# A change to a kernel

A Trainium2 kernel in raw Bass. Each change is traced through the code before it is run; then its result is given, and at the end why.

## The inputs

From the reference program:

~~~python
kernel_name = 'mk_seq_preln_d1_jaxref_r8_2e1bd5'
_drawn_inputs = setup_inputs
def setup_inputs(seed: int=0):
    np.random.seed(seed)
    _w = jnp.asarray
    def _L0_attn_setup():
        import math
        import jax, jax.numpy as jnp
        import numpy as np
        H = 16
        EPS = 1e-06
        def _rmsnorm(x, w):
            xf = x.astype(jnp.float32)
            y = xf * jax.lax.rsqrt(jnp.mean(xf * xf, axis=-1, keepdims=True) + EPS)
            return (y * w).astype(x.dtype)
        key = jax.random.key(seed)
        ks = jax.random.split(key, 4)
        B, S, D = (4, 192, 256)
        return {'x': jax.random.normal(ks[0], (B, S, D), jnp.float32), 'w_qkv': jax.random.normal(ks[1], (D, 3 * D), jnp.float32) * (1.0 / math.sqrt(D)), 'b_qkv': jnp.zeros((3 * D,), jnp.float32), 'q_ln_w': jnp.ones((D,), jnp.float32), 'k_ln_w': jnp.ones((D,), jnp.float32), 'w_out': jax.random.normal(ks[2], (D, D), jnp.float32) * (1.0 / math.sqrt(D)), 'b_out': jnp.zeros((D,), jnp.float32)}
    _L0_attn_in = _L0_attn_setup()
    def _L0_ffn_setup():
        import jax, jax.numpy as jnp
        import numpy as np
        HIDDEN = 256
        INTER = 688
        LUT_SIZE = 16
        def _ghost_linear(x, idx, lut):
            w = lut[idx]
            return jnp.einsum('bsh,oh->bso', x, w)
        key = jax.random.key(seed)
        k_x, k_lut, k_g, k_u, k_d = jax.random.split(key, 5)
        x = jax.random.normal(k_x, (2, 512, HIDDEN), dtype=jnp.float32)
        lut = jax.random.normal(k_lut, (LUT_SIZE,), dtype=jnp.float32) * 0.02
        gate_idx = jax.random.randint(k_g, (INTER, HIDDEN), 0, LUT_SIZE, dtype=jnp.int32)
        up_idx = jax.random.randint(k_u, (INTER, HIDDEN), 0, LUT_SIZE, dtype=jnp.int32)
        down_idx = jax.random.randint(k_d, (HIDDEN, INTER), 0, LUT_SIZE, dtype=jnp.int32)
        return {'x': x, 'lut': lut, 'gate_idx': gate_idx, 'up_idx': up_idx, 'down_idx': down_idx}
    _L0_ffn_in = _L0_ffn_setup()
    _d = {'L0_attn_x': _L0_attn_in['x'], 'L0_attn_w_qkv': _L0_attn_in['w_qkv'], 'L0_attn_b_qkv': _L0_attn_in['b_qkv'], 'L0_attn_q_ln_w': _L0_attn_in['q_ln_w'], 'L0_attn_k_ln_w': _L0_attn_in['k_ln_w'], 'L0_attn_w_out': _L0_attn_in['w_out'], 'L0_attn_b_out': _L0_attn_in['b_out'], 'L0_ffn_lut': _L0_ffn_in['lut'], 'L0_ffn_gate_idx': _L0_ffn_in['gate_idx'], 'L0_ffn_up_idx': _L0_ffn_in['up_idx'], 'L0_ffn_down_idx': _L0_ffn_in['down_idx']}
    _x0 = _d['L0_attn_x']
    _d['L0_attn_x'] = jax.random.normal(jax.random.fold_in(jax.random.key(seed), 1), (4, 1024, 256), dtype=_x0.dtype)
    del _x0
    return _d
def setup_inputs(seed=0):
    import zlib
    import numpy as np
    out = dict(_drawn_inputs(seed))
    spreads = {'L0_attn_b_qkv': (0.0, 0.1),
     'L0_attn_q_ln_w': (1.0, 0.6),
     'L0_attn_k_ln_w': (1.0, 0.587),
     'L0_attn_b_out': (0.0, 0.1)}
    factors = {}
    for name, (base, spread) in spreads.items():
        noise = np.random.default_rng([zlib.crc32(name.encode()), seed]).standard_normal(out[name].shape)
        drawn = base * np.exp(spread * noise) if base else spread * noise
        out[name] = jnp.asarray(drawn.astype(out[name].dtype))
    for name, factor in factors.items():
        out[name] = (out[name] * factor).astype(out[name].dtype)
    return out
~~~

## The kernel

This version passes the check below. Parts that the changes do not touch are left out, as marked.

~~~python
import struct
from contextlib import ExitStack
import concourse.bass as bass
from concourse import mybir
F32 = mybir.dt.float32
F32R = mybir.dt.float32r
BF16 = mybir.dt.bfloat16
I32 = mybir.dt.int32
ALU = mybir.AluOpType
ACT = mybir.ActivationFunctionType
AX_X = mybir.AxisListType.X
P = 128
BANK = 512
MASKED = -1.0e30
LEAST = -3.0e38
TWO_ONES = struct.unpack("<f", struct.pack("<I", 0x3F803F80))[0]
class Tally:
    def __init__(self, eng):
        self.eng, self.seen = eng, {}
    def __call__(self, sem, by=1):
        name = sem.name
        self.seen[name] = (sem, self.seen.get(name, (sem, 0))[1] + by)
        return self.seen[name][1]
    def count(self, sem):
        return self.seen.get(sem.name, (sem, 0))[1]
    def settle(self):
        self.eng.drain()
        for sem, n in self.seen.values():
            self.eng.sem_inc(sem, -n)
        self.seen = {}
def layer_kernel(nc, x, w_qkv, b_qkv, q_ln_w, k_ln_w, w_out, b_out, lut, gate_idx, up_idx, down_idx, out):
    B, S, D = x.shape
    H = 16
    HD = D // H
    INTER = gate_idx.shape[0]
    NLUT = lut.shape[0]
    KD = D // P
    RT = S // P
    GH = 4
    NG = H // GH
    QC = 256
    NQC = S // QC
    NTERM = 6
    Q_PART = [0, 0, 0, 1, 1, 2]
    K_PART = [0, 1, 2, 0, 1, 0]
    KROWS = NTERM * HD
    SROWS = KROWS + 3
    OC = (INTER + P - 1) // P
    OCP = OC * P
    LAST = INTER - (OC - 1) * P
    WCOLS = 2 * KD * OCP + OC * D
    UP0, DOWN0 = KD * OCP, 2 * KD * OCP
# ... lines 53 to 55 left out
    CH = 512
    NCHUNK = B * S // CH
    TC = CH // P
    UNITS = [(qc, kt) for qc in range(NQC) for kt in range(2 * qc + 2)]
    NU = len(UNITS)
# ... lines 61 to 79 left out
    FILL_LEAD = 6
# ... lines 81 to 88 left out
    for t in range(RT):
        STEPS.append([("X", t)] + ([("T", t - 2)] if t >= 2 else []))
        STEPS.append([("Q", t)])
        STEPS.append([("K", t)] + ([("R", t - 1)] if t >= 1 else []))
    STEPS += [[("T", RT - 2)], [("R", RT - 1)], [], [("T", RT - 1)]]
    STATS_UNITS = [2, 3, 4, 5]
    EARLY_V = 2
    LUT_UNITS = [l for l in range(NU) if not is_diag((l + 1) % NU)]
    assert len(LUT_UNITS) * NG == NLUT * LUTB
    TAIL = [("C", NG - 1, NQC - 1), ("OT", 3), ("OP", 6), ("OP", 7)]
    def place_jobs(carry, nxt):
        jobs = {u: [] for u in range(NG * NU)}
        if carry:
            for u, job in zip([0, 2, 5, 7], TAIL, strict=True):
                jobs[u].append(job + ("before",))
        for g in range(NG):
            for l, qc in CHUNK_END.items():
                u = NU * g + l + (4 if qc == NQC - 2 else 3)
                if u < NG * NU:
                    jobs[u].append(("C", g, qc))
# ... lines 109 to 115 stand in the diff
        for t, u in zip(range(EARLY_V, RT), [1, 3, 6, 8, 14, 15], strict=True):
            jobs[u].append(("V", t))
        g0 = (NG - 1) * NU
        for u, job in [(5, ("OT", 0)), (6, ("OP", 0)), (7, ("OP", 1)), (9, ("OT", 1)), (10, ("OP", 2)),
                       (11, ("OP", 3)), (16, ("OT", 2)), (17, ("OP", 4)), (18, ("OP", 5))]:
            jobs[g0 + u].append(job)
        if nxt:
            jobs[g0 + 13].append(("V", 0))
            jobs[g0 + 19].append(("V", 1))
        return jobs
    NRING = 3
    def turns(uses):
        return {use: i % NRING for i, use in enumerate(uses)}
# ... lines 129 to 135 left out
    with ExitStack() as ctx:
        def sb(name, shape, dt=F32):
            return ctx.enter_context(nc.sbuf_tensor(name, shape, dt))
        def sem(name):
            return ctx.enter_context(nc.semaphore(name))
        ident = sb("ident", [P, P])
        identb = sb("identb", [P, P], BF16)
# ... lines 143 to 160 left out
        probs = sb("probs", [P, 2, GH, QC])
        maxj = sb("maxj", [P, NRING, BANK], BF16)
        mdiag = sb("mdiag", [P, GH * RT])
        mfull = sb("mfull", [P, GH * RT])
# ... lines 165 to 168 left out
        oT = sb("oT", [P, 2, QC])
        rden = sb("rden", [P, 2, 2, GH])
        attn = sb("attn", [P, RT, D])
# ... lines 172 to 174 left out
        idxT = sb("idxT", [P, WCOLS], BF16)
        wlook = sb("wlook", [P, WCOLS])
        picked = sb("picked", [P, 2, BANK])
        with ExitStack() as attention:
            def sba(name, shape, dt=F32):
                return attention.enter_context(nc.sbuf_tensor(name, shape, dt))
# ... lines 181 to 183 left out
            parts = sba("parts", [P, 3, 4, S], BF16)
            rest = sba("rest", [P, 2, BANK])
            qs = [sba(f"qs{g}", [P, GH, S], BF16) for g in range(NG)]
            ks = [sba(f"ks{g}", [P, GH, S], BF16) for g in range(NG)]
            vaug = sba("vaug", [P, RT, H, 32])
# ... lines 189 to 194 left out
        parts_dram = nc.dram_tensor("parts_scratch", (3, 4, P, S), BF16, kind="Internal").ap()
        x2_dram = nc.dram_tensor("x2_scratch", (B * S, D), F32, kind="Internal").ap()
        sc = ctx.enter_context(nc.psum_tensor("sc", [P, 2, GH, QC], F32))
        mx = ctx.enter_context(nc.psum_tensor("mx", [P, 2, BANK], F32))
        ov = ctx.enter_context(nc.psum_tensor("ov", [P, BANK], F32))
        ms = ctx.enter_context(nc.psum_tensor("ms", [P, BANK], F32))
        scf = sc[:].rearrange("p a h q -> p (a h q)")
        PROLOGUE = [ms[:, :]] + [scf[:, BANK * i:BANK * (i + 1)] for i in range(3)]
        RING = [ms[:, :], mx[:, 0, :], mx[:, 1, :]]
        class Banks:
            def __init__(self):
                self.turn, self.turns = 0, None
            def of(self, *use):
                if self.turns is None:
                    k = self.turn % len(PROLOGUE)
                    self.turn += 1
                    return k, PROLOGUE[k]
                k = self.turns[use]
                return k, RING[k]
# ... lines 214 to 220 stand in the diff
        bank_free = [sem(f"bank_free{i}") for i in range(4)]
        misc_act, misc_dve = sem("misc_act"), sem("misc_dve")
        var_ready, rstd_ready = sem("var_ready"), sem("rstd_ready")
        ss_ready, rs_ready, qkn_ready = sem("ss_ready"), sem("rs_ready"), sem("qkn_ready")
        p1_ready, r1_ready, p2_ready, rest_free = sem("p1_ready"), sem("r1_ready"), sem("p2_ready"), sem("rest_free")
        parts_ready, parts_stored = sem("parts_ready"), sem("parts_stored")
        stack_ready = [sem(f"stack_ready{g}") for g in range(NG)]
# ... lines 228 to 238 left out
        dve_self, pool_self = sem("dve_self"), sem("pool_self")
# ... lines 240 to 249 left out
        x_flat = x.rearrange("b s d -> (b s) d")
        out_flat = out.rearrange("b s d -> (b s) d")
        x2f = xin[:, :, :].rearrange("p (c t) d -> p c t d", c=2)
        silu = probs[:, :, :, :].rearrange("p a h q -> p a (h q)")[:, :, 0:CH]
# ... lines 254 to 264 stand in the diff
        TB = [ov[:, :], ms[:, :]]
        block = ctx.enter_context(nc.Block())
        @block.sync
        def _(sp):
            n = Tally(sp)
            sp.dma_start(bias_row[:, 0:3 * D], b_qkv.partition_broadcast(3)).then_inc(bias_in, 16)
            sp.dma_start(bias_row[:, 3 * D:], b_out.partition_broadcast(3)).then_inc(bias_in, 16)
            sp.dma_start(xin[:, :, :], x_rows[0]).then_inc(x_in, 16)
            sp.dma_start(wqkv[:, :, :], w_qkv.rearrange("(k p) n -> p k n", p=P)).then_inc(weights_in, 16)
            sp.wait_ge(bias_cut_ready, 1)
            for i in range(3):
                sp.dma_start(bias[i:i + 1, :], bias_cut[i:i + 1, i, :]).then_inc(bias_placed, 16)
            sp.dma_start(lnw[:, 0:D], q_ln_w.partition_broadcast(P)).then_inc(consts_in, 16)
# ... lines 278 to 290 stand in the diff
                    for j, part in enumerate(terms):
                        sp.dma_start(dst[HD * j:HD * (j + 1), :, :],
                                     parts_dram[part, half, p0:p0 + GH * HD, :].rearrange("(h d) s -> d h s", h=GH)
                                     ).then_inc(stack_ready[g], 16)
            def shift(g):
                sp.wait_ge(mcutT_ready, n(mcutT_ready))
                for i in range(3):
                    sp.dma_start(qs[g][KROWS + i:KROWS + i + 1, :, :].rearrange("p h (t n) -> p (h t) n", n=P),
                                 mcutT[32 * i:32 * (i + 1), :]).then_inc(shift_ready, 16)
            def x2_out(r0, t):
# ... lines 301 to 308 stand in the diff
            def body(b, carry, nxt):
                if nxt:
                    sp.wait_ge(xin_used, n(xin_used))
                    sp.dma_start(xin[:, :, :], x_rows[b + 1]).then_inc(x_in, 16)
                sp.wait_ge(stack_free, n(stack_free))
                stack(NG - 1)
                if carry:
                    for t in (RT - 2, RT - 1):
# ... lines 317 to 327 stand in the diff
                    sp.wait_ge(stack_free, n(stack_free))
                    stack(1)
                    sp.wait_ge(stack_free, n(stack_free))
                    stack(2)
                else:
                    sp.wait_ge(stack_free, n(stack_free, NG - 1))
                r0 = b * S
                for t in range(2):
                    sp.dma_start(xres[:, t, :], x_flat[bass.ds(r0 + t * P, P), :]).then_inc(xres_in[t], 16)
                for t in range(RT - 2 if nxt else RT):
                    if t == 4 and nxt:
                        shift(0)
                    x2_out(r0, t)
                    if t + 2 < RT:
                        sp.dma_start(xres[:, t % 2, :],
                                     x_flat[bass.ds(r0 + (t + 2) * P, P), :]).then_inc(xres_in[t % 2], 16)
# ... lines 344 to 349 left out
            for c in range(2):
                sp.wait_ge(f_x2_used, n(f_x2_used))
# ... lines 352 to 354 left out
            def ffn_pair(i, more):
                for c in range(2):
                    r0 = (2 * i + c) * CH
                    for t in range(TC):
                        sp.wait_ge(f_out_ready, n(f_out_ready))
                        sp.dma_start(out_flat[bass.ds(r0 + t * P, P), :], yt[:, t % 2, :]).then_inc(f_stored[t % 2], 16)
                    if more:
                        sp.wait_ge(f_x2_used, n(f_x2_used))
# ... lines 363 to 369 left out
        def _(pool):
            n = Tally(pool)
            nc.gpsimd.memset(ident[:, :], 0.0).then_inc(pool_self, 1)
            pool.wait_ge(pool_self, 1)
            nc.gpsimd.affine_select(out=ident[:, :], in_=ident[:, :], compare_op=ALU.not_equal, fill=1.0, base=0,
                                    pattern=[[-1, P]], channel_multiplier=1).then_inc(pool_self, 1)
            pool.wait_ge(pool_self, 2)
            nc.gpsimd.tensor_copy(identb[:, :], ident[:, :])
            nc.gpsimd.memset(causal[:, :], 0.0).then_inc(pool_self, 1)
            pool.wait_ge(pool_self, 3)
# ... lines 380 to 384 left out
            def last_part(t):
                pool.wait_ge(p2_ready, n(p2_ready))
                r = rest[:, t % 2, :].rearrange("p (a r) -> p a r", a=4)
# ... lines 388 to 394 stand in the diff
                nc.gpsimd.tensor_tensor(rstd[:, 0:m], var[:, 0:m], minus_half[:, 0:m], ALU.pow).then_inc(rstd_ready, 1)
            def roots_of_qk(t):
                pool.wait_ge(ss_ready, n(ss_ready))
                nc.gpsimd.tensor_scalar(sse[:, t % 2, :], ss[:, t % 2, :], D * 1e-6, None, ALU.add).then_inc(pool_self, 1)
                pool.wait_ge(pool_self, n(pool_self))
# ... lines 400 to 405 stand in the diff
                    if kind == "K":
# ... lines 407 to 415 stand in the diff
                jobs = place_jobs(carry, nxt)
                step = 0
                for u in range(NG * NU):
                    l = u % NU
                    if is_diag(l):
                        pool.wait_ge(exp_diag, n(exp_diag))
                        p = probs[:, u % 2, :, 0:P]
                        nc.gpsimd.affine_select(out=p, in_=p, compare_op=ALU.is_ge, fill=0.0, base=0,
                                                pattern=[[0, GH], [1, P]], channel_multiplier=-1).then_inc(masked, 1)
                    for job in jobs.get(u - 2, []):
                        if job[0] == "T":
                            last_part(job[1])
                    for job in jobs.get(u - 1, []):
                        if job[0] == "K":
                            roots_of_qk(job[1])
                    if nxt and u == STATS_UNITS[-1] + 1:
                        roots_of_rows(RT)
# ... lines 433 to 452 left out
        def _(act):
            n = Tally(act)
            def x_part(t):
                act.wait_ge(misc_act, n(misc_act))
                k, m = banks.of("X", t)
                nc.scalar.copy(xnT[:, :, t * P:(t + 1) * P],
                               m[:, 0:D].rearrange("p (k r) -> p k r", k=KD)).then_inc(bank_free[k], 1)
# ... lines 460 to 464 left out
            def qk_part(i, t):
                act.wait_ge(misc_act, n(misc_act))
                k, m = banks.of("QK"[i], t)
                nc.scalar.copy(qkraw[:, t % 2, i * D:(i + 1) * D], m[:, 0:D])
                last = nc.scalar.activation(sqj[:, i, :], m[:, 0:D], ACT.Square, accum_out=ss[:, t % 2, i:i + 1])
                if i == 0:
                    last.then_inc(bank_free[k], 1)
                else:
                    last.then_inc(ss_ready, 1)
                    act.drain().then_inc(bank_free[k], 1)
            def t_part(t):
                act.wait_ge(misc_act, n(misc_act))
                k, m = banks.of("T", t)
                nc.scalar.copy(parts[:, 0, :, t * P:(t + 1) * P],
                               m.rearrange("p (a r) -> p a r", a=4)).then_inc(p1_ready, 1)
            def second_part(t):
                act.wait_ge(r1_ready, n(r1_ready))
# ... lines 482 to 496 stand in the diff
                    if kind == "X":
                        x_part(t)
                    elif kind in "QK":
                        qk_part("QK".index(kind), t)
                    elif kind == "T":
                        t_part(t)
                for kind, t in STEPS[i - 1] if i else []:
# ... lines 504 to 511 stand in the diff
                v_part(t)
            n.settle()
            def body(b, carry, nxt):
                jobs = place_jobs(carry, nxt)
                banks.turns = BODY_TURNS[carry, nxt]
                def out_chunk(u):
                    act.wait_ge(av_done, u + 1)
                    c = u // NU * NQC + CHUNK_END[u % NU]
                    nc.scalar.copy(oT[:, c % 2, :], ov[:, 0:QC]).then_inc(oT_ready, 1)
                def job_part(job):
# ... lines 522 to 530 left out
                    elif kind == "OT":
                        act.wait_ge(misc_act, n(misc_act))
                        k, m = banks.of(*job)
                        nc.scalar.copy(attnT[:, :, :, :].rearrange("p t k r -> p (t k r)"), m).then_inc(bank_free[k], 1)
# ... lines 535 to 561 left out
            def x_high(c, p):
                act.wait_ge(f_tr_ready, n(f_tr_ready))
                nc.scalar.copy(xTh[:, c, :, 2 * p * P:2 * (p + 1) * P].rearrange("p k (t r) -> p t k r", t=2),
                               TB[p].rearrange("p (t k r) -> p t k r", t=2, k=KD)).then_inc(f_xhi_ready, 1)
            act.wait_ge(lut_done, 1)
            act.wait_ge(stacks_read, 1)
            nc.scalar.copy(whi[:, :], wlook[:, :]).then_inc(f_w_hi, 1)
# ... lines 569 to 571 left out
            def ffn_pair(more):
                for c in range(2):
                    for oc in range(OC):
                        act.wait_ge(f_gu_ready, n(f_gu_ready))
                        nc.scalar.activation(silu[:, oc % 2, :], GB[oc % 2], ACT.Silu).then_inc(f_silu_ready, 1)
                        if oc in (2, 4) and (more or c == 0):
                            x_high(1 - c, oc // 2 - 1)
# ... lines 579 to 582 left out
        @block.vector
        def _(dve):
            n = Tally(dve)
            def own():
                nc.vector.engine_nop().then_inc(dve_self, 1)
                dve.wait_ge(dve_self, n(dve_self))
            def signal(s):
# ... lines 590 to 595 stand in the diff
            nc.vector.tensor_tensor(bias_rest[:, :], bias_row[:, :], bias_cut[:, 0, :], ALU.subtract)
            own()
            nc.vector.tensor_copy(bias_cut[:, 1, :], bias_rest[:, :])
            own()
            nc.vector.tensor_tensor(bias_cut[:, 2, :], bias_rest[:, :], bias_cut[:, 1, :],
                                    ALU.subtract).then_inc(bias_cut_ready, 1)
            def rows_var(m):
                own()
                for t in range(m):
                    nc.vector.bn_aggr(mv[:, t, :], stats[:, t, :])
                own()
# ... lines 607 to 623 left out
            def qk_norm(t):
                dve.wait_ge(rs_ready, n(rs_ready))
                for i in range(2):
                    last = nc.vector.scalar_tensor_tensor(
                        out=qkn[:, i * D:(i + 1) * D], in0=qkraw[:, t % 2, i * D:(i + 1) * D],
                        scalar=rs[:, t % 2, i:i + 1], in1=lnw[:, i * D:(i + 1) * D], op0=ALU.mult, op1=ALU.mult)
                last.then_inc(qkn_ready, 1)
            def t_part(t):
# ... lines 632 to 634 left out
                nc.vector.tensor_tensor(rest[:, t % 2, :].rearrange("p (a r) -> p a r", a=4),
                                        m.rearrange("p (a r) -> p a r", a=4),
                                        parts[:, 0, :, t * P:(t + 1) * P], ALU.subtract).then_inc(bank_free[k], 1)
                signal(r1_ready)
            def fill_part(group, f):
# ... lines 640 to 642 left out
                for qt, k0, w, col, diag in pieces:
                    src = m[:, col:col + w]
                    at = slice(h * RT + qt, h * RT + qt + 1)
                    if diag:
                        last = nc.vector.tensor_tensor_reduce(
                            out=maxj[:, k, col:col + w], in0=src, in1=causal[:, BANK - w:], scale=1.0, scalar=LEAST,
                            op0=ALU.add, op1=ALU.max, accum_out=mdiag[:, at])
                    else:
                        last = nc.vector.reduce_max(mfull[:, at], src, AX_X)
                last.then_inc(bank_free[k], 1)
# ... lines 653 to 666 left out
            def n_part(group):
# ... lines 668 to 670 left out
                signal(mcutT_ready)
            dve.sem_inc(xn_free, 2)
            dve.sem_inc(rest_free, 2)
            for i in range(RT // 2):
# ... lines 675 to 678 left out
            nc.vector.tensor_scalar(lnw[:, 0:D], lnw[:, 0:D], float(D ** 0.5) / float(HD ** 0.5), None, ALU.mult)
            nc.vector.tensor_scalar(lnw[:, D:], lnw[:, D:], float(D ** 0.5), None, ALU.mult)
            own()
            for step in STEPS:
# ... lines 683 to 688 stand in the diff
                        t_part(t)
# ... lines 690 to 722 stand in the diff
            cut_maxima()
            n_part(0)
            for f in EARLY:
                fill_part(1, f)
            dve.sem_inc(picked_free, 2)
            for i in range(2):
                dve.sem_inc(x2_stored[i], 16)
            n.settle()
            def body(b, carry, nxt):
                jobs = place_jobs(carry, nxt)
                banks.turns = BODY_TURNS[carry, nxt]
                step = 0
                def job_part(job):
# ... lines 736 to 742 left out
                    elif kind == "C":
# ... lines 744 to 749 left out
                        nc.vector.tensor_tensor(
                            attn[:, 2 * qc:2 * qc + 2, g * GH * HD:(g + 1) * GH * HD].rearrange("p t (h c) -> p t h c", h=GH),
                            o[:, :, :, 0:HD], rden[:, qc % 2, :, :].unsqueeze(3).broadcast_to([P, 2, GH, HD]),
                            ALU.mult).then_inc(bank_free[k], 1)
                    elif kind == "OP":
# ... lines 755 to 761 left out
                        signal(x2_ready)
                for u in range(NG * NU):
                    g, l = divmod(u, NU)
                    for job in jobs[u - 1] if u else []:
                        job_part(job)
                    for group, f in fills_of(u, nxt):
                        fill_part(group, f)
                    if l == CUT_UNIT and (nxt or g < NG - 1):
# ... lines 770 to 776 stand in the diff
                        i, j = step % LUTB, step // LUTB
                        dve.wait_ge(picked_free, n(picked_free))
                        nc.vector.tensor_scalar(picked[:, step % 2, :], idxT[:, bass.ds((b * LUTB + i) * BANK, BANK)],
# ... lines 780 to 782 left out
                for job in jobs[NG * NU - 1] + ([] if nxt else TAIL):
# ... lines 784 to 792 left out
            signal(stacks_read)
# ... lines 794 to 804 left out
            def x_low(c, p):
                dve.wait_ge(f_xhi_ready, n(f_xhi_ready))
                cols = slice(2 * p * P, 2 * (p + 1) * P)
# ... lines 808 to 811 left out
            for i in range(2):
                dve.sem_inc(f_stored[i], 16)
# ... lines 814 to 816 left out
            nc.vector.tensor_tensor(wlo[:, :], wlook[:, :], whi[:, :].bitcast(F32), ALU.subtract).then_inc(f_w_ready, 1)
# ... lines 818 to 852 left out
        def _(pe):
# ... lines 854 to 863 left out
            def transpose_rows(t):
                m = take("X", t)
                pe.wait_ge(xn_ready, n(xn_ready))
                for h in range(KD):
                    last = nc.tensor.transpose(m[:, h * P:(h + 1) * P], xn[:, t % 2, h * P:(h + 1) * P], ident[:, :])
                last.then_inc(misc_act, 1)
            def project(kind, t):
                m = take(kind, t)
                c0 = "QKV".index(kind) * D
                nc.tensor.matmul(m[:, 0:D], ones3[:, :], bias[:, c0:c0 + D], start=True, stop=False)
                for h in range(KD):
                    last = nc.tensor.matmul(m[:, 0:D], xnT[:, h, t * P:(t + 1) * P], wqkv[:, h, c0:c0 + D],
                                            start=False, stop=h == KD - 1)
                    if kind == "Q" and h == 0:
                        last.then_inc(xn_free, 1)
                last.then_inc(misc_act, 1)
# ... lines 880 to 882 left out
            def transpose_qk(t):
                m = take("T", t)
                pe.wait_ge(qkn_ready, n(qkn_ready))
                for a in range(4):
                    last = nc.tensor.transpose(m[:, a * P:(a + 1) * P], qkn[:, a * P:(a + 1) * P], ident[:, :])
                last.then_inc(misc_act, 1)
            def fill(group, f):
# ... lines 890 to 892 left out
                for qt, k0, w, col, _ in pieces:
                    last = nc.tensor.matmul(m[:, col:col + w], qs[g][0:KROWS, h, qt * P:(qt + 1) * P],
                                            ks[g][0:KROWS, h, k0:k0 + w], start=True, stop=True)
                last.then_inc(fill_ready, 1)
            def transpose_maxima(group):
                m = take("N", group)
                pe.wait_ge(mcut_ready, n(mcut_ready))
                nc.tensor.transpose(m[0:96, 0:P // 2].bitcast(BF16), mcut[:, :, :].rearrange("p a c -> p (a c)"),
                                    identb[:, :]).then_inc(misc_dve, 1)
            def scores(g, l, u):
                qc, kt = UNITS[l]
                w = width(l)
                q0 = (qc + 1) * QC - w
                if l == 0:
                    pe.wait_ge(shift_ready, n(shift_ready, 48))
                for h in range(GH):
                    last = nc.tensor.matmul(sc[:, u % 2, h, 0:w], ks[g][0:SROWS, h, kt * P:(kt + 1) * P],
                                            qs[g][0:SROWS, h, q0:q0 + w], start=True, stop=True)
                last.then_inc(sc_ready, 1)
            for k in range(4):
                pe.sem_inc(bank_free[k], 1)
# ... lines 914 to 923 left out
                        project("K", t)
                    elif kind == "T":
                        transpose_qk(t)
# ... lines 927 to 945 stand in the diff
                fill(0, f)
            transpose_maxima(0)
            for t in range(EARLY_V):
                project("V", t)
# ... lines 950 to 958 stand in the diff
                banks.turns = BODY_TURNS[carry, nxt]
                total = NG * NU
                def job_part(job):
# ... lines 962 to 970 left out
                    elif kind == "T":
                        if job[1] == 0:
                            pe.wait_ge(stack_ready[NG - 1], n(stack_ready[NG - 1], 2 * NTERM * 16))
# ... lines 974 to 976 left out
                    elif kind == "C":
# ... lines 978 to 981 left out
                        for i in range(2):
                            last = nc.tensor.transpose(m[:, i * P:(i + 1) * P],
                                                       oT[:, (g * NQC + qc) % 2, i * P:(i + 1) * P], ident[:, :])
                        last.then_inc(misc_dve, 1)
                    elif kind == "OT":
                        evacuated("C", NG - 1, *job[1:])
                        m = take(*job)
                        for i in range(2):
                            for k in range(KD):
                                last = nc.tensor.transpose(m[:, (i * KD + k) * P:(i * KD + k + 1) * P],
                                                           attn[:, 2 * job[1] + i, k * P:(k + 1) * P], ident[:, :])
                        last.then_inc(misc_act, 1)
                    elif kind == "OP":
# ... lines 995 to 997 left out
                        for k in range(KD):
                            last = nc.tensor.matmul(m[:, 0:D], attnT[:, job[1] % 2, k, :], wout[:, k, :],
                                                    start=False, stop=k == KD - 1)
                        last.then_inc(misc_dve, 1)
                for u in range(total):
                    g, l = divmod(u, NU)
                    fills = fills_of(u, nxt)
                    def some_fills(k):
                        for _ in range(min(k, len(fills))):
                            group, f = fills.pop(0)
                            if f == 0 and group != NG - 1 or (group, f) == (NG - 1, 0) and not nxt:
                                pe.wait_ge(stack_ready[group % NG], n(stack_ready[group % NG], 2 * NTERM * 16))
# ... lines 1010 to 1012 left out
                    if is_diag(l):
                        pe.sem_inc(exp_diag, 1)
# ... lines 1015 to 1029 left out
                    for h in range(GH):
                        last = nc.tensor.matmul(ov[32 * h:32 * (h + 1), QC - w:QC],
                                                vaug[:, kt, g * GH + h, :], probs[:, u % 2, h, 0:w],
                                                start=kt == 0, stop=kt == 2 * qc + 1)
                        if h == 0 and l == NU - 3:
                            last.then_inc(stack_free, 1)
                    last.then_inc(av_done, 1)
# ... lines 1037 to 1048 left out
            def transpose_pair(c, p):
                for i in range(2):
                    t = 2 * p + i
                    pe.wait_ge(f_xn_ready, n(f_xn_ready))
                    for k in range(KD):
                        last = nc.tensor.transpose(TB[p][:, (i * KD + k) * P:(i * KD + k + 1) * P],
                                                   xnf[:, t, k * P:(k + 1) * P], ident[:, :])
                last.then_inc(f_tr_ready, 1)
# ... lines 1057 to 1060 left out
            pe.sem_inc(f_gu_free, 2)
            pe.sem_inc(f_y_free, 2)
# ... lines 1063 to 1065 left out
            def ffn_pair(more):
                for c in range(2):
                    ahead = more or c == 0
                    for oc in range(OC):
                        pe.wait_ge(f_gu_free, n(f_gu_free))
                        for col0, dst in ((0, GB[oc % 2]), (UP0, UB[oc % 2])):
                            terms = [(k, wh, xh) for k in range(KD) for wh, xh in ((1, 1), (0, 1), (1, 0))]
                            for i, (k, wh, xh) in enumerate(terms):
                                last = nc.tensor.matmul(dst, weight(col0 + k * OCP + oc * P, P, wh), (xTh if xh else xTl)[:, c, k, :],
                                                        start=i == 0, stop=i == len(terms) - 1)
                        last.then_inc(f_gu_ready, 1)
                        if ahead and oc in (1, 3):
                            transpose_pair(1 - c, oc // 2)
                    for p in range(TC // 2):
                        for pieces in (range(OC - 1), range(OC - 1, OC)):
                            for i in range(2):
# ... lines 1082 to 1084 left out
                                for oc in pieces:
                                    if t == 0:
                                        pe.wait_ge(f_h_ready, n(f_h_ready))
                                    for j, (hh, wh) in enumerate(((1, 1), (0, 1), (1, 0))):
                                        last = nc.tensor.matmul(YB[i][:, 0:D], (hhi if hh else hlo)[:, oc, t * P:(t + 1) * P],
                                                                weight(DOWN0 + oc * D, D, wh), start=oc == 0 and j == 0,
                                                                stop=oc == OC - 1 and j == 2)
                                if OC - 1 in pieces:
                                    last.then_inc(f_y_ready, 1)
# ... lines 1094 to 1101 left out
def kernel(**inputs):
# ... lines 1103 to 1108 left out
    for name in _INS:
        a = _np.ascontiguousarray(inputs[name])
        arrays[f"in_{name}_dram"] = a
        args.append(nc.dram_tensor(f"in_{name}_dram", a.shape, _mybir.dt.from_np(a.dtype), kind="ExternalInput").ap())
    shape = inputs['L0_attn_x'].shape
    args.append(nc.dram_tensor("out_0_dram", shape, _mybir.dt.float32, kind="ExternalOutput").ap())
# ... lines 1115 to 1117 left out
~~~

## The check

Each version is built for the chip and then run in the instruction-level simulator with its race detector on. The run must end, and the outputs must be finite and agree with the reference within bounds. A version can fail by a data race, a semaphore race, a deadlock, NaN or inf, wrong values, a read of memory that it has not written, or a refusal by the build. The simulator fills memory that was never written with NaN and refuses most reads of bytes that still belong to an earlier tile.

## Change 1, to the kernel above

~~~diff
--- before.py
+++ after.py
@@ -109,7 +109,7 @@
             if g < NG - 1 or nxt:
                 jobs[NU * g + CUT_UNIT + 1].append(("N", (g + 1) % NG))
         if nxt:
-            free = [u for u in range(STATS_UNITS[-1] + 4, 3 * NU - FILL_LEAD - 7) if not jobs[u]]
+            free = [u for u in range(STATS_UNITS[-1] + 2, 3 * NU - FILL_LEAD - 7) if not jobs[u]]
             for u, step in zip(free, STEPS, strict=False):
                 jobs[u] += step
             assert len(free) >= len(STEPS)
@@ -214,7 +214,7 @@
         bias_in, consts_in, weights_in, x_in = sem("bias_in"), sem("consts_in"), sem("weights_in"), sem("x_in")
         bias_cut_ready, bias_placed, made = sem("bias_cut_ready"), sem("bias_placed"), sem("made")
         vaug_made = sem("vaug_made")
-        idx_in, idx_used = [sem("idx_in0"), sem("idx_in1")], sem("idx_used")
+        idx_in, idx_read = sem("idx_in"), sem("idx_read")
         idx_cast, idx_bank, idx_bank_free = sem("idx_cast"), sem("idx_bank"), sem("idx_bank_free")
         xin_used = sem("xin_used")
         xn_ready, xn_free = sem("xn_ready"), sem("xn_free")
@@ -254,11 +254,23 @@
         hf = xnT[:, :, 0:CH]
         yt = x2t
         xnf = attn[:, 0:TC, :]
-        idx_i = probs[:, :, :, :].rearrange("p a h q -> p a (h q)").bitcast(I32)
+        idx_i = wlook[:, :].bitcast(I32)
+        idx_gu = idx_i[:, 0:2 * OC * D].rearrange("p (g c d) -> p g c d", g=2, c=OC)
+        idx_down = idx_i[:, 2 * OC * D:2 * OC * D + KD * INTER].rearrange("p (h n) -> p h n", h=KD)
+        idx_gub = probs[:, :, :, :].rearrange("p a h q -> p (a h q)").bitcast(BF16)[:, 0:2 * OC * D].rearrange("p (g c d) -> p g c d", g=2, c=OC)
+        idx_downb = attn[:, :, :].rearrange("p t d -> p (t d)").bitcast(BF16)[:, 0:KD * INTER].rearrange("p (h n) -> p h n", h=KD)
+        IDX_BANKS = []
+        for i in range(2):
+            for k in range(KD):
+                IDX_BANKS.append((P, (i * KD + k) * OCP, INTER,
+                                  [idx_gub[0:min(P, INTER - c * P), i, c, k * P:(k + 1) * P] for c in range(OC)]))
+        for c0, c1 in ((0, 4), (4, OC - 1), (OC - 1, OC)):
+            rows = min(P, INTER - c0 * P)
+            IDX_BANKS.append((rows, DOWN0 + c0 * D, (c1 - c0) * D,
+                              [idx_downb[:, h, c * P:c * P + rows] for c in range(c0, c1) for h in range(KD)]))
         bias_row = attn[0:3, 0:4, :].rearrange("p a d -> p (a d)")
         bias_rest = attn[0:3, 4:8, :].rearrange("p a d -> p (a d)")
         bias_cut = parts[0:3, :, 0, :]
-        idx_bf = oT[:, :, :].rearrange("p a q -> p (a q)").bitcast(BF16)
         GB = [scf[:, 0:BANK], scf[:, BANK:2 * BANK]]
         UB = [scf[:, 2 * BANK:3 * BANK], scf[:, 3 * BANK:4 * BANK]]
         YB = [mx[:, 0, :], mx[:, 1, :]]
@@ -278,13 +290,14 @@
             sp.dma_start(lnw[:, D:], k_ln_w.partition_broadcast(P)).then_inc(consts_in, 16)
             sp.dma_start(wout[:, :, :], w_out.rearrange("(k p) n -> p k n", p=P)).then_inc(weights_in, 16)
             sp.dma_start(lut_sb[:, :], lut.partition_broadcast(P)).then_inc(consts_in, 16)
-            def parts_out(half):
-                sp.wait_ge(parts_ready, n(parts_ready))
-                cols = slice(half * S // 2, (half + 1) * S // 2)
-                sp.dma_start(parts_dram[:, :, :, cols].rearrange("i a p s -> p i a s"),
-                             parts[:, :, :, cols]).then_inc(parts_stored, 16)
-                if half == 1:
-                    sp.wait_ge(parts_stored, n(parts_stored, 32))
+            def parts_out(quarters):
+                for i in quarters:
+                    sp.wait_ge(parts_ready, n(parts_ready))
+                    cols = slice(i * S // 4, (i + 1) * S // 4)
+                    sp.dma_start(parts_dram[:, :, :, cols].rearrange("i a p s -> p i a s"),
+                                 parts[:, :, :, cols]).then_inc(parts_stored, 16)
+                if 3 in quarters:
+                    sp.wait_ge(parts_stored, n(parts_stored, 4 * 16))
             def stack(g):
                 p0 = (g % 2) * (GH * HD)
                 for dst, half, terms in ((qs[g], g // 2, Q_PART), (ks[g], 2 + g // 2, K_PART)):
@@ -301,8 +314,7 @@
                 sp.wait_ge(x2_ready, n(x2_ready))
                 sp.dma_start(x2_dram[bass.ds(r0 + t * P, P), :], x2t[:, t % 2, :]).then_inc(x2_stored[t % 2], 16)
             sp.sem_inc(stack_free, 1)
-            parts_out(0)
-            parts_out(1)
+            parts_out(range(4))
             for g in range(NG - 1):
                 stack(g)
             shift(0)
@@ -317,11 +329,11 @@
                         x2_out((b - 1) * S, t)
                 shift(1)
                 if nxt:
-                    parts_out(0)
+                    parts_out((0, 1))
                 shift(2)
                 if nxt:
                     sp.wait_ge(stack_free, n(stack_free))
-                    parts_out(1)
+                    parts_out((2, 3))
                     stack(0)
                 shift(3)
                 if nxt:
@@ -388,7 +400,7 @@
                 cols = slice(t * P, (t + 1) * P)
                 nc.gpsimd.tensor_tensor(parts[:, 2, :, cols], r, parts[:, 1, :, cols],
                                         ALU.subtract).then_inc(rest_free, 1)
-                if t % (RT // 2) == RT // 2 - 1:
+                if t % 2 == 1:
                     pool.drain().then_inc(parts_ready, 1)
             def roots_of_rows(m):
                 pool.wait_ge(var_ready, n(var_ready))
@@ -400,6 +412,9 @@
                 nc.gpsimd.tensor_tensor(rs[:, t % 2, :], sse[:, t % 2, :], minus_half[:, 0:2],
                                         ALU.pow).then_inc(rs_ready, 1)
             pool.sem_inc(pool_self, -3)
+            nc.gpsimd.memset(vaug[:, :, :, :].rearrange("p t h c -> p (t h c)"), 0.0).then_inc(pool_self, 1)
+            pool.wait_ge(pool_self, n(pool_self))
+            nc.gpsimd.memset(vaug[:, :, :, HD:HD + 1], 1.0).then_inc(vaug_made, 1)
             roots_of_rows(RT)
             for step in STEPS:
                 for kind, t in step:
@@ -407,9 +422,7 @@
                         roots_of_qk(t)
                     elif kind == "T":
                         last_part(t)
-            nc.gpsimd.memset(vaug[:, :, :, :].rearrange("p t h c -> p (t h c)"), 0.0).then_inc(pool_self, 1)
-            pool.wait_ge(pool_self, n(pool_self))
-            nc.gpsimd.memset(vaug[:, :, :, HD:HD + 1], 1.0).then_inc(vaug_made, 1)
+            pool.wait_ge(idx_read, 1)
             nc.gpsimd.memset(wlook[:, :], 0.0)
             n.settle()
             def body(b, carry, nxt):
@@ -482,15 +495,11 @@
                 nc.scalar.copy(parts[:, 1, :, t * P:(t + 1) * P],
                                rest[:, t % 2, :].rearrange("p (a r) -> p a r", a=4)).then_inc(p2_ready, 1)
             banks = Banks()
-            IDX = [(src, oc * P, min(P, INTER - oc * P), D) for src in (gate_idx, up_idx) for oc in range(OC)]
-            IDX += [(down_idx, hb * P, P, INTER) for hb in range(KD)]
-            def load_indices(m):
-                src, r0, rows, wide = IDX[m]
-                if m >= 2:
-                    act.wait_ge(idx_used, n(idx_used))
-                act.dma_start(idx_i[0:rows, m % 2, 0:wide], src[r0:r0 + rows, :]).then_inc(idx_in[m % 2], 16)
-            load_indices(0)
-            load_indices(1)
+            full = (OC - 1) * P
+            for i, src in enumerate((gate_idx, up_idx)):
+                act.dma_start(idx_gu[:, i, 0:OC - 1, :], src[0:full, :].rearrange("(c p) d -> p c d", p=P)).then_inc(idx_in, 16)
+                act.dma_start(idx_gu[0:LAST, i, OC - 1, :], src[full:, :]).then_inc(idx_in, 16)
+            act.dma_start(idx_down[:, :, :], down_idx.rearrange("(h p) n -> p h n", p=P)).then_inc(idx_in, 16)
             act.wait_ge(made, 1)
             for i, step in enumerate(STEPS):
                 for kind, t in step:
@@ -504,8 +513,15 @@
                     if kind == "T":
                         second_part(t)
             second_part(RT - 1)
-            for m in range(2, len(IDX)):
-                load_indices(m)
+            act.wait_ge(idx_in, 5 * 16)
+            for i in range(2):
+                nc.scalar.copy(idx_gub[:, i, 0:OC - 1, :], idx_gu[:, i, 0:OC - 1, :])
+                nc.scalar.copy(idx_gub[0:LAST, i, OC - 1, :], idx_gu[0:LAST, i, OC - 1, :])
+            nc.scalar.copy(idx_downb[:, :, :], idx_down[:, :, :]).then_inc(idx_cast, 1)
+            for seq, (rows, c0, cols, _) in enumerate(IDX_BANKS):
+                act.wait_ge(idx_bank, seq + 1)
+                nc.scalar.copy(idxT[0:rows, c0:c0 + cols],
+                               PROLOGUE[seq % 4].bitcast(BF16)[0:rows, 0:cols]).then_inc(idx_bank_free, 1)
             act.wait_ge(vaug_made, 1)
             banks.turns = START_TURNS
             for t in range(EARLY_V):
@@ -590,6 +606,10 @@
                 nc.vector.engine_nop().then_inc(s, 1)
             banks = Banks()
             nc.vector.memset(ones3[:, :], 1.0)
+            nc.vector.memset(mfull[:, :], LEAST)
+            for c in [k * OCP for k in range(2 * KD)]:
+                nc.vector.memset(idxT[:, c + INTER:c + OCP], -1.0)
+            nc.vector.memset(idxT[:, DOWN0 + (OC - 1) * D:], -1.0)
             dve.wait_ge(bias_in, 16 * 2)
             nc.vector.tensor_copy(bias_cut[:, 0, :], bias_row[:, :])
             own()
@@ -683,6 +703,8 @@
                 for kind, t in step:
                     if kind == "X" and 0 < t < RT - 1:
                         norm_tile(t + 1)
+                        if t <= NG:
+                            nc.vector.memset(ks[t - 1][KROWS:SROWS, :, :].rearrange("p h s -> p (h s)").bitcast(F32), TWO_ONES)
                     if kind == "R":
                         qk_norm(t)
                     elif kind == "T":
@@ -690,33 +712,6 @@
                     else:
                         banks.of(kind, t)
             n.settle()
-            nc.vector.memset(mfull[:, :], LEAST)
-            for g in range(NG):
-                nc.vector.memset(ks[g][KROWS:SROWS, :, :].rearrange("p h s -> p (h s)").bitcast(F32), TWO_ONES)
-            for c in [k * OCP for k in range(2 * KD)]:
-                nc.vector.memset(idxT[:, c + INTER:c + OCP], -1.0)
-            nc.vector.memset(idxT[:, DOWN0 + (OC - 1) * D:], -1.0)
-            own()
-            IDX = []
-            for src_col in (0, UP0):
-                for oc in range(OC):
-                    rows = P if oc < OC - 1 else LAST
-                    IDX.append((rows, [(src_col + k * OCP + oc * P, rows, P, k) for k in range(KD)]))
-            for hb in range(KD):
-                IDX.append((P, [(DOWN0 + oc * D + hb * P, P, P if oc < OC - 1 else LAST, oc) for oc in range(OC)]))
-            seq = 0
-            for m, (rows, blocks) in enumerate(IDX):
-                wide = INTER if m >= 2 * OC else D
-                dve.wait_ge(idx_in[m % 2], n(idx_in[m % 2], 16))
-                nc.vector.tensor_copy(idx_bf[0:rows, 0:wide], idx_i[0:rows, m % 2, 0:wide]).then_inc(idx_cast, 1)
-                if m + 2 < len(IDX):
-                    signal(idx_used)
-                for col, cols, prt, k in blocks:
-                    seq += 1
-                    dve.wait_ge(idx_bank, seq)
-                    last = nc.vector.tensor_copy(idxT[0:prt, col:col + cols],
-                                                 PROLOGUE[seq % 2][0:prt, 0:cols // 2].bitcast(BF16))
-                    last.then_inc(idx_bank_free, 1)
             banks.turns = START_TURNS
             for f in range(NF):
                 fill_part(0, f)
@@ -770,7 +765,8 @@
                         cut_maxima()
                     if nxt and u in STATS_UNITS:
                         batch_stats(STATS_UNITS.index(u))
-                    for job in jobs.get(u + 1, []):
+                    soon = STATS_UNITS[-1] + 1
+                    for job in [job for v in range(NG * NU) if max(v - 2, soon) == u for job in jobs[v]]:
                         if job[0] == "X":
                             norm_tile(job[1])
                     if nxt and l in LUT_UNITS:
@@ -927,19 +923,18 @@
             for job in (("Q", RT - 1), ("K", RT - 1), ("T", RT - 2), ("T", RT - 1)):
                 evacuated(*job)
             n.settle()
-            seq = 0
-            for m in range(2 * OC + KD):
-                pe.wait_ge(idx_cast, m + 1)
-                blocks = KD if m < 2 * OC else OC
-                rows = LAST if m < 2 * OC and m % OC == OC - 1 else P
-                for kb in range(blocks):
-                    cols = LAST if m >= 2 * OC and kb == OC - 1 else P
-                    if seq >= 2:
-                        pe.wait_ge(idx_bank_free, seq - 1)
-                    seq += 1
-                    nc.tensor.transpose(PROLOGUE[seq % 2][0:cols, 0:rows // 2].bitcast(BF16),
-                                        idx_bf[0:rows, kb * P:kb * P + cols], identb[0:rows, 0:rows]).then_inc(idx_bank, 1)
-            pe.wait_ge(idx_bank_free, seq)
+            pe.wait_ge(idx_cast, 1)
+            pe.sem_inc(idx_read, 1)
+            for seq, (rows, _, _, blocks) in enumerate(IDX_BANKS):
+                if seq >= 4:
+                    pe.wait_ge(idx_bank_free, seq - 3)
+                m, col = PROLOGUE[seq % 4].bitcast(BF16), 0
+                for block in blocks:
+                    last = nc.tensor.transpose(m[0:rows, col:col + block.shape[0]], block,
+                                               identb[0:block.shape[0], 0:block.shape[0]])
+                    col += block.shape[0]
+                last.then_inc(idx_bank, 1)
+            pe.wait_ge(idx_bank_free, len(IDX_BANKS))
             pe.wait_ge(stack_ready[0], n(stack_ready[0], 2 * NTERM * 16))
             banks.turns = START_TURNS
             for f in range(NF):
@@ -950,9 +945,10 @@
             pe.wait_ge(stack_ready[1], n(stack_ready[1], 2 * NTERM * 16))
             for f in EARLY:
                 fill(1, f)
+                if f == 2:
+                    scores(0, 0, 0)
+                    scores(0, 1, 1)
             evacuated("V", EARLY_V - 1)
-            scores(0, 0, 0)
-            scores(0, 1, 1)
             n.settle()
             def body(b, carry, nxt):
                 jobs = place_jobs(carry, nxt)
~~~

### Trace

1. Hunks in order.
 - `free` starts at `STATS_UNITS[-1] + 2` = 7 instead of 9.
 - Semaphores: one `idx_in`, and `idx_read` replaces `idx_used`.
 - Index staging moves to `wlook` (int32), `probs` and `attn` (bf16), and `IDX_BANKS` is added.
 - `parts_out` goes by quarters, and `parts_ready` is raised at every odd t.
 - Pool: the `vaug` memsets move forward, and the `wlook` memset waits on `idx_read`.
 - ACT: five index DMAs, casts, and copies out of four PSUM banks.
 - DVE: memsets of `mfull`, the `idxT` padding and the `ks` rows move forward, and the index loop goes.
 - DVE: `norm_tile` runs at unit `max(v-2, 6)`.
 - PE: seven banks of transposes, and the first scores move inside the `EARLY` loop.

2. Sizes. INTER=688 gives OC=6, OCP=768, LAST=48, KD=2. WCOLS = 3072 + 1536 = 4608. `idx_i` uses 3072 + 1376 = 4448, inside `wlook`. `idx_gub` needs 3072 bf16 and `probs` holds 4096. `idx_downb` needs 1376 bf16, that is 688 fp32 columns of `attn`'s 2048. All fit.

3. Layout of `IDX_BANKS`. Gate with i=0, k=0: blocks of 128 rows five times and then 48, so 688 bf16 columns of a 1024-column bank, copied to `idxT[:, 0:688]`. The removed code put block (k, oc) at `k*OCP + oc*P`, the same place. i=1 starts at 2*768 = 1536 = UP0. Down, c0=0: eight blocks give 1024 columns, exactly 2 KiB, ordered c then h, equal to `DOWN0 + oc*D + hb*P`. c0=4 gives 128 rows and 256 columns; c0=5 gives 48 rows and 256 columns. Each run is even and starts on a 4-byte boundary, which is the form in which the Trainium skill's PSUM page says a 2-byte transpose lands each element correctly. The input partitions match `identb[0:block.shape[0], ...]`. The values are right.

4. Is every staged byte written before it is read? For c=5 the DMA and cast write rows 0:48, and the transpose reads `0:min(P, 48)`. Down uses all 128 rows. `act.wait_ge(idx_in, 5 * 16)` waits for the total of exactly five DMAs, so partial counts cannot mislead it. The casts on ACT are int32 to bf16 with values 0..15, exact in both. The skill does not list int32 as forbidden on ScalarE, whose computation is fp32.

5. Order of casts and transposes. The last cast raises `idx_cast`, and ScalarE's queue is strict FIFO, so the earlier casts precede it. PE waits for 1, then increments `idx_read`, and only then does Pool clear `wlook`. Every read of the int32 data is therefore closed. The transposes read `probs` and `attn`, not `wlook`.

6. Bank handshake. PE fills seq 0..3 freely. At seq=4 it waits `idx_bank_free` >= 1, which frees bank 0; at seq=6, >= 3, which frees bank 2. ACT waits `idx_bank` >= seq+1. At the end PE waits 7. Before the loop, `evacuated` for Q7, K7, T6 and T7 covers all four prologue banks. ACT reads one bank while PE writes others. No collision and no cycle.

7. Could `attn` staging meet the bias rows? `bias_row` is attn tiles 0..3 on three partitions. DVE's last read of it precedes `bias_cut_ready`; SP then places `bias`, PE projects with it, and ACT waits `misc_act` long before the cast. `probs` has no earlier prologue user on the printed lines. The first exp on ACT comes after ACT's wait for `idx_bank` = 7, and DVE's first `attn` write after the staging lies behind fills that PE issues after the transposes. Closed both ways.

8. `idxT` writers. DVE sets -1 in the padding and in all of the last down block, and ACT then overwrites rows 0:48 of that block. An `own()` stands between the memset and `bias_cut_ready`, and the chain of step 7 reaches ACT. DVE reads `idxT` in the body: ACT raises `idx_bank_free`, PE waits 7, then its fills raise `fill_ready`, on which DVE's fills depend. The removed local `own()` leaves no gap.

9. `ks` rows. The memset runs for t=1,2,3,4, giving ks[0..3], rows 96:99. The stack DMAs write rows 0:96 only. Later DVE signals such as `r1_ready` and the chain through parts to the stacks precede PE's scores. `mfull` is likewise set many `own()` calls before `reduce_max` writes it.

10. Pool. After `pool.sem_inc(pool_self, -3)` the memset raises it to 1 and `n(pool_self)` is 1; the later `roots_of_qk` waits count on from there. The second `vaug` memset follows the wait and raises `vaug_made`, which ACT takes before its V copies. The skill's warning that Pool instructions in sequence are not a barrier is about different Q7 cores; here the wait orders two writes of the same partitions.

11. Quarters. T=1,3,5,7 raise `parts_ready` four times, each after `pool.drain()`. SP waits 1,2,3,4, storing columns 0:256 to 768:1024. `parts_stored` must reach 64 before stacking. In the body the calls are (0,1) and (2,3), and only the second contains 3, so `n(parts_stored, 64)` is again the batch's full total. Does the first quarter overwrite `parts_dram` while `stack(NG - 1)` reads it? T(0) on PE waits for that group's `stack_ready`, and `parts_ready` comes behind it. Closed.

12. Schedule. NU=20. Without a carry, X(0) sits at unit 7; with a carry, 7 holds OP 7, and 8 appears to hold the chunk-end job (`CHUNK_END` is left out), so 9 is first again. For v=7, `max(5, 6)` = 6; v=9 gives 7; a middle v=20 gives 18. Each X is handled once. At unit 6 DVE waits for the roots Pool computes at its unit 6, which need `batch_stats` of unit 5. The index entries for units 6 to 9 are non-diagonal, so Pool has no mask to wait for at 6. PE takes `xn` at unit 7. Buffer `xn[t % 2]` needs Q(t-2), at least five steps before X(t), so v-2 is still behind it.

13. Do the earlier X steps overwrite `xnT` still needed by V? V(2..7) run at 1,3,6,8,14,15. X(2) is seven free slots in, at 13 or later, after V(2) at 1; X(5) to X(7) come after unit 21. V(0) and V(1) were done earlier. PE order plus `misc_act` protects each tile.

14. Moved scores. They write `sc`, whose prologue banks were released in step 6. `scores(0,0,0)` waits `shift_ready` 48; SP's `shift(0)` needs DVE's `n_part(0)`, which needs `transpose_maxima(0)`, already issued. DVE handles that before the EARLY fills, so PE's pause creates no cycle. Whether `EARLY` contains 2 is on a line left out; nothing printed contradicts it. `evacuated("V", ...)` keeps its place after the fills, ahead of the body.

15. Forecast: no fault follows from the printed lines. The riskiest new access is Pool's clear of `wlook` over freshly cast indices, closed by `pool.wait_ge(idx_read, 1)` behind `pe.wait_ge(idx_cast, 1)`. The residual risks are the hidden `EARLY` list and the shifted job schedule. A pass is expected.

Verdict before the run: it passes the check (chance of passing: 83 in 100).

### Result

The version passed the check.

## Why change 1 passed

A near version deadlocked:

~~~text
DeadlockException: Deadlock detected!
simulate(): machine quiescent with 54 timeline(s) still parked — deadlock:
  core 0 I-1819: parked on SemWait { wait: SyncWait { sync_type: semaphore, id: 120, ant_name: Some("misc_act"), wait_mode: sem_ge_imm, wait_value: Some(6), wait_reg: None }, receive_overhead_ns: 8 }
  core 0 I-271: parked on SemWait { wait: SyncWait { sync_type: semaphore, id: 140, ant_name: Some("mcutT_ready"), wait_mode: sem_ge_imm, wait_value: Some(1), wait_reg: None }, receive_overhead_ns: 0 }
[cut]
~~~

From that version to this one:

~~~diff
--- before.py
+++ after.py
@@ -766,5 +766,6 @@
                     if nxt and u in STATS_UNITS:
                         batch_stats(STATS_UNITS.index(u))
-                    for job in jobs.get(u + (1 if u < STATS_UNITS[-1] + 3 else 2), []):
+                    soon = STATS_UNITS[-1] + 1
+                    for job in [job for v in range(NG * NU) if max(v - 2, soon) == u for job in jobs[v]]:
                         if job[0] == "X":
                             norm_tile(job[1])
~~~

The easiest thing to break was the pairing of each X job with one `norm_tile`. In a body with `carry`, `TAIL` takes units 0, 2, 5 and 7, and V(5) takes unit 8. The V jobs are placed only after `free` is computed; its first entry is 9, taking the left-out `CHUNK_END` to put a chunk-end job at 8 and, like `CUT_UNIT`, none at 9, and X(0) sits at 9.

In the near version, `u + (1 if u < STATS_UNITS[-1] + 3 else 2)` gives 8 for u=7 and 10 for u=8. No u gives 9, so X(0) never gets its `norm_tile`. PE then waits at `pe.wait_ge(xn_ready, n(xn_ready))` without ever raising `misc_act` for that job.

The message fits. Before X(0), the jobs V(2), OT(3), V(3), V(4) and V(5) raise `misc_act` five times, so the parked wait for 6 is very likely ACT's for X(0). The `mcutT_ready` wait is likely downstream.

Without a carry, X(0) is at 7 and Q(0) at 9, so the hole does no harm there.

The passing line, `max(v - 2, soon) == u`, gives each v exactly one u: 7 gives 6, 8 gives 6, 9 gives 7 and 10 gives 8. The deciding rule comes from the code: every X job needs exactly one producer of `xn`.

On a chip. No chip run of this version is shown, and a pass in the simulator leaves that open.

The trace in hindsight. Step 12 decided it. It ran the new index for v=7, 9 and 20 and placed X(0) at 9 under a carry, which is exactly the unit the near version skips. Step 15 put the `wlook` clear first and left the shifted schedule as a residual risk; the near run shows that the schedule was the sharper risk. Steps 12 and 14 rest in part on left-out lines: `CHUNK_END`, `CUT_UNIT` and `is_diag`, the body of `norm_tile`, and `EARLY`. The pass settles, for the simulator, the doubts about the job schedule and about the scores placed inside the `EARLY` loop.

To carry over. When a lookahead changes from one unit to two at a threshold, list the units it maps to on both sides and check that each job is hit exactly once, for every flag combination such as `carry` that moves jobs.
